# A change to a kernel

A Trainium2 kernel in raw Bass. Each change is traced through the code before it is run; then its result is given, and at the end why.

## The inputs

From the reference program:

~~~python
kernel_name = 'mk_adj_ffn_d2_adj_r2_2b304d'
~~~

The reference program's inputs, by name, type and shape:

~~~text
x: float32 [8192, 128]
adj: int32 [8192, 8192]
L0_gnn_W: float32 [128, 128]
L0_gnn_a: float32 [256, 1]
L0_ffn_W_gat: float32 [128, 16]
L0_ffn_att_src: float32 [4, 4]
L0_ffn_att_dst: float32 [4, 4]
L0_ffn_b_gat: float32 [16]
L0_ffn_ln_gamma: float32 [16]
L0_ffn_ln_beta: float32 [16]
L0_ffn_W1: float32 [4, 128, 256]
L0_ffn_b1: float32 [4, 256]
L0_ffn_W2: float32 [4, 256, 128]
L0_ffn_b2: float32 [4, 128]
L0_ffn_edge_index: int32 [2, 524288]
L1_gnn_W1: float32 [128, 128]
L1_gnn_b1: float32 [128]
L1_gnn_W2: float32 [128, 128]
L1_gnn_Ww: float32 [1, 128]
L1_gnn_bw: float32 [1]
L1_ffn_router_w: float32 [8, 128]
L1_ffn_w1: float32 [8, 341, 128]
L1_ffn_w2: float32 [8, 128, 341]
L1_ffn_w3: float32 [8, 341, 128]
~~~

## The kernel

This version passes the check below. Parts that the changes do not touch are left out, as marked.

~~~python
import math
from contextlib import ExitStack
import concourse.bass as bass
from concourse import mybir
ALU = mybir.AluOpType
ACT = mybir.ActivationFunctionType
AX = mybir.AxisListType
F32 = mybir.dt.float32
BF16 = mybir.dt.bfloat16
I32 = mybir.dt.int32
U16 = mybir.dt.uint16
U8 = mybir.dt.uint8
FP8 = mybir.dt.float8e4
P = 128
BANK = 512
EPS = 1e-5
LOW = 1e30
CW = 1024
REACH = 20.0
STEEP = 50.0
# ... lines 21 to 26 stand in the diff
    def __init__(self, eng, sem):
        self.eng, self.sem, self.n = eng, sem, 0
    def __call__(self, ins):
        self.n += 1
        ins.then_inc(self.sem, 1)
        self.eng.wait_ge(self.sem, self.n)
class Phase:
# ... lines 34 to 43 left out
    def sbuf(self, name, shape, dtype=F32):
        return self.stack.enter_context(self.nc.sbuf_tensor(f"{self.tag}_{name}", shape, dtype))
    def psum(self, name, shape, dtype=F32):
        return self.stack.enter_context(self.nc.psum_tensor(f"{self.tag}_{name}", shape, dtype))
    def sem(self, name):
        sem = self.nc.alloc_semaphore(f"{self.tag}_{name}")
        self.taken.append(sem.num)
        return sem
    def sems(self, *names):
        return [self.sem(n) for n in names]
def norm_whole(nc, dve, step, X, Y, work, small, rsqrt_ready, sqrt_done, width):
    T = X.shape[1]
# ... lines 56 to 66 left out
def make_identity(nc, ident):
    with Phase(nc, "id") as ph:
        zeroed, made = ph.sems("zeroed", "made")
        with nc.Block() as block:
            @block.gpsimd
            def _(pool):
                nc.gpsimd.memset(ident[:], 0.0).then_inc(zeroed, 1)
                pool.wait_ge(zeroed, 1)
                nc.gpsimd.affine_select(out=ident[:], in_=ident[:], compare_op=ALU.not_equal, fill=1.0, base=0,
                                        pattern=[[-1, P]], channel_multiplier=1).then_inc(made, 1)
                pool.wait_ge(made, 1)
def project_edges(nc, ident, x, X, W_gat, att_src, att_dst, XT, tab, rows):
    N, D = x.shape
    T = N // P
# ... lines 81 to 83 left out
    HE = W_gat.shape[1]
    NH, NE = att_src.shape
    with Phase(nc, "pj1") as ph:
# ... lines 87 to 94 left out
        w_in, exp_ok, var_ok, sqrt_ok, rstd_ok, dve_step, y_ok = ph.sems("w_in", "exp_ok", "var_ok", "sqrt_ok", "rstd_ok", "dve_step", "y_ok")
        xt_ok, xt_out, h_ok, tab_ok, tab_out = ph.sems("xt_ok", "xt_out", "h_ok", "tab_ok", "tab_out")
        x_in = [ph.sem(f"x_in{q}") for q in range(Q)]
# ... lines 98 to 100 left out
        with nc.Block() as block:
            @block.sync
            def _(sp):
                xv = x.rearrange("(t p) d -> p t d", p=P)
                for q in range(Q):
                    sp.dma_start(Y[:, quarter(q), :], xv[:, quarter(q), :]).then_inc(x_in[q], 16)
                sp.dma_start(Wg[:], W_gat).then_inc(w_in, 16)
                for k, v in enumerate((att_src, att_dst)):
                    sp.dma_start(att[:, k, :], v.rearrange("(o h) e -> o (h e)", o=1).to_broadcast([P, HE])).then_inc(w_in, 16)
                sp.wait_ge(tab_ok, 1)
                sp.dma_start(tab.rearrange("(t p) c -> p t c", p=P), rows[:]).then_inc(tab_out, 16)
                sp.wait_ge(tab_out, 16)
# ... lines 113 to 152 left out
            def _(act):
                for q in range(Q):
                    nc.scalar.activation(E[:, quarter(q), :], X[:, quarter(q), :], ACT.Exp).then_inc(exp_ok, 1)
                for q in range(Q):
                    act.wait_ge(var_ok, q + 1)
                    nc.scalar.activation(rstd[:, quarter(q)], var[:, quarter(q)], ACT.Sqrt).then_inc(sqrt_ok, 1)
                    act.wait_ge(rstd_ok, q + 1)
                    for t in range(q * QT, (q + 1) * QT):
                        ins = nc.scalar.activation(Y[:, t, :], X[:, t, :], ACT.Identity, bias=shift[:, t:t + 1], scale=rstd[:, t:t + 1])
                        if t % 4 == 3:
                            ins.then_inc(y_ok, 1)
                    for g in range(q * QT // 4, (q + 1) * QT // 4):
                        act.wait_ge(xt_ok, g + 1)
                        nc.scalar.copy(XT[:, 4 * g:4 * g + 4, :], PS[:, g % 4, :].rearrange("p (t d) -> p t d", t=4)).then_inc(xt_out, 1)
# ... lines 167 to 187 left out
def adjacency_rows(adj):
    return adj.rearrange("(q t p) (c w) -> q c t p w", t=4, p=P, w=CW)
def sort_and_project(nc, ident, edge_index, N, rec, plan, ctl, repeat,
                     x, W, a, H, stored_rows, WD, srow, scol, dcol, low, levels, adj, packed_adj, weights):
    E = edge_index.shape[1]
    CE = E // P
    NF = N // P
    GC = 8
    GB = 64
# ... lines 197 to 203 left out
    T, D = H.shape[1], H.shape[2]
    G = T // 4
    assert T * D == 2 * CE and CE >= 4 * 4 * D
    with Phase(nc, "sort") as ph:
        partB = ph.sbuf("partB", [P, CE], BF16)
        recs = ph.sbuf("recs", [P, CE + 2 * GC, 3], I32)
        value = ph.sbuf("value", [P, P, GC], BF16)
# ... lines 211 to 213 left out
        partC, offC = both[:, 0, :], both[:, 1, :]
        with Phase(nc, "pack") as pk:
# ... lines 216 to 229 left out
            src_in, dst_in, made, z_ok, step_p, dve_step, cnt_ok, tot_ok = pk.sems(
                "src_in", "dst_in", "made", "z_ok", "step_p", "dve_step", "cnt_ok", "tot_ok")
            packed, node_ok, recs_set = pk.sems("packed", "node_ok", "recs_set")
# ... lines 233 to 251 left out
            BLOCKS, RT = T // 4, 4
            KB = CW // P
            groups = [(q, 0, EARLY) for q in range(BLOCKS)] + [(0, EARLY, 3), (0, EARLY + 3, KB - EARLY - 3)]
            unit = [(k, q, c0 + c, c, c == n - 1) for k, (q, c0, n) in enumerate(groups) for c in range(n)]
            UNITS = len(unit)
            ends = [u for u in range(UNITS) if unit[u][4]]
            left = [len(groups[k::2]) for k in range(2)]
            RAW = [spare[:, o:o + CW].bitcast(I32) for o in [k * CW for k in range(4)] + [CE + k * CW for k in range(1, 4)]]
            raw_bits = [r.bitcast(FP8).rearrange("p (w k) -> p w k", k=4) for r in RAW]
            NR = len(RAW)
            PKW = EARLY * KB * WORDS
            PKD = [word[:, 2 * T + k * (PKW // 2):2 * T + (k + 1) * (PKW // 2)].bitcast(U16) for k in range(2)]
            assert 2 * T + PKW <= CW and EARLY == 3
            BP = pk.psum("bp", [P, 2, BANK])
            room_ok, word_ok, weights_ok, eaten, emptied = pk.sems("room_ok", "word_ok", "weights_ok", "eaten", "emptied")
# ... lines 267 to 269 left out
            raw_in = [pk.sem(f"raw_in{k}") for k in range(NR)]
            pk_out = [pk.sem(f"pk_out{k}") for k in range(2)]
# ... lines 272 to 278 left out
            ST = pk.psum("st", [P, BANK])
            w_in, last_in, wt_ok, wt_out, wa_ok, wa_out, eps_ok, summed, mean_ok, measured, std_ok, rstd_ok, h_ok = pk.sems(
                "w_in", "last_in", "wt_ok", "wt_out", "wa_ok", "wa_out", "eps_ok", "summed", "mean_ok", "measured", "std_ok", "rstd_ok", "h_ok")
            t_ok, t_out, d_ok, scol_ok, s_turned, s_rows, s_out, ext_ok, ext_turned, diag_ok, all_ok = pk.sems(
                "t_ok", "t_out", "d_ok", "scol_ok", "s_turned", "s_rows", "s_out", "ext_ok", "ext_turned", "diag_ok", "all_ok")
            x_in = [pk.sem(f"x_in{k}") for k in range(4)]
            h_out = [pk.sem(f"h_out{k}") for k in range(2)]
            HC = CE // 2
# ... lines 287 to 290 left out
            with nc.Block() as block:
                @block.sync
                def _(sp):
                    ev = edge_index.rearrange("k (p c) -> k p c", p=P)
                    rows = adjacency_rows(adj)
                    sp.dma_start(src, ev[0]).then_inc(src_in, 16)
                    sp.dma_start(Wt, W).then_inc(w_in, 16)
                    for k in range(2):
                        sp.dma_start(a2[:, k:k + 1], a[k * D:(k + 1) * D, :]).then_inc(w_in, 16)
                    sp.dma_start(Wlast, W[D - 1:D, :].to_broadcast([P, D])).then_inc(last_in, 16)
                    sp.dma_start(dst, ev[1]).then_inc(dst_in, 16)
                    sp.wait_ge(room_ok, 1)
                    for s in range(UNITS * RT):
                        q, c, t = unit[s // RT][1], unit[s // RT][2], s % RT
                        if s >= NR:
                            sp.wait_ge(eaten, s - NR + 1)
                        sp.dma_start(RAW[s % NR], rows[q, c, t]).then_inc(raw_in[s % NR], 16)
                @block.gpsimd
                def _(pool):
# ... lines 310 to 326 left out
                    def keep(some):
                        for k in some:
                            q, c0, n = groups[k]
                            pool.wait_ge(emptied, ends[k] + 1)
                            pool.dma_start(packed_adj[q, :, c0 * KB * WORDS:(c0 + n) * KB * WORDS],
                                           PKD[k % 2][:, 0:n * KB * WORDS]).then_inc(pk_out[k % 2], 16)
# ... lines 333 to 336 left out
                    for k in range(2):
                        pool.wait_ge(pk_out[k], 16 * left[k])
                @block.vector
                def _(dve):
# ... lines 341 to 352 left out
                    nc.vector.tensor_scalar(weights[:], of_word[:], lane[:, 1:2].bitcast(F32), None, ALU.mult).then_inc(weights_ok, 1)
# ... lines 354 to 465 left out
                def _(act):
                    xv = x.rearrange("(g t p) d -> g p t d", p=P, t=4)
                    def load(u):
                        act.dma_start(XR[:, u % 4], xv[u % G]).then_inc(x_in[u % 4], 16)
                    def empty(some):
                        for u in some:
                            k, c = unit[u][0], unit[u][3]
                            act.wait_ge(eaten, RT * (u + 1))
                            if c == 0 and k >= 2:
                                act.wait_ge(pk_out[k % 2], 16 * (k // 2))
                            nc.scalar.copy(PKD[k % 2][:, c * KB * WORDS:(c + 1) * KB * WORDS], BP[:, u % 2, 0:KB * WORDS]).then_inc(emptied, 1)
# ... lines 477 to 501 left out
                    for g in range(G + 1):
# ... lines 503 to 511 left out
                        if g:
# ... lines 513 to 515 left out
                            nc.scalar.copy(XT[(g - 1) % 2], TP[:, (g - 1) % 2, :].rearrange("p (t d) -> p t d", t=4)).then_inc(t_out, 1)
# ... lines 517 to 526 left out
                    nc.scalar.copy(srows, ST[0:T, 0:P]).then_inc(s_rows, 1)
# ... lines 528 to 533 left out
                    for k in range(2):
                        act.wait_ge(pk_out[k], 16 * left[k])
# ... lines 536 to 538 left out
                    nc.scalar.copy(recs[:, 0:CE, 0], S[1][:]).then_inc(recs_set, 1)
# ... lines 540 to 542 left out
                def _(pe):
# ... lines 544 to 554 left out
                    def pack(some):
                        for u in some:
                            if u >= 2:
                                pe.wait_ge(emptied, u - 1)
                            for t in range(RT):
                                s = u * RT + t
                                pe.wait_ge(raw_in[s % NR], 16 * (s // NR + 1))
                                for k in range(KB):
                                    o = k * WORDS + t * (WORDS // 4)
                                    ins = nc.tensor.matmul(BP[:, u % 2, o:o + WORDS // 4], raw_bits[s % NR][:, k * P:(k + 1) * P, 0], weights[:],
                                                           start=True, stop=True)
                                ins.then_inc(eaten, 1)
# ... lines 567 to 583 left out
                    pack(range(AMID, AFTER))
                    pe.wait_ge(scol_ok, 1)
                    nc.tensor.transpose(ST[0:T, 0:P], scol[:], ident[:]).then_inc(s_turned, 1)
                    pe.wait_ge(ext_ok, 1)
                    nc.tensor.transpose(MS[0:2, 0:P], ext[:], ident[:]).then_inc(ext_turned, 1)
                    pack(range(AFTER, UNITS))
                    pe.wait_ge(diag_ok, 1)
                    nc.tensor.matmul(MS[:, P:P + 2], one2, diag[:], start=True, stop=True).then_inc(all_ok, 1)
        with Phase(nc, "bucket") as pb:
            OFC = [pb.sbuf(f"OFC{k}", [P, NF, GC], BF16) for k in range(2)]
            OPC = [pb.sbuf(f"OPC{k}", [P, P, GC], BF16) for k in range(2)]
# ... lines 595 to 603 stand in the diff
            mosti = pb.sbuf("mosti", [P, 2], I32)
# ... lines 605 to 610 stand in the diff
            same_hot, same_counted, same_ok, zero_ok, made, cleared, empty_ok, dve_step, held_ok, base_ok, rounds_ok, placed = pb.sems(
                "same_hot", "same_counted", "same_ok", "zero_ok", "made", "cleared", "empty_ok", "dve_step", "held_ok", "base_ok", "rounds_ok", "placed")
            fill_out, plan_out, pool_step, rows_in, passed = pb.sems("fill_out", "plan_out", "pool_step", "rows_in", "passed")
            COUNT, EDGE = 3, 13
            slots = rec.rearrange("(p c) k -> p c k", p=P)
            with nc.Block() as block:
                @block.gpsimd
                def _(pool):
                    nc.gpsimd.iota(tile_no[:], pattern=[[1, NF], [0, GB]], base=0, channel_multiplier=0,
                                   allow_small_or_imprecise_dtypes=True).then_inc(made, 1)
                    nc.gpsimd.memset(empty[:, :, 0], P).then_inc(empty_ok, 1)
                    nc.gpsimd.memset(empty[:, :, 1], 0).then_inc(empty_ok, 1)
                    nc.gpsimd.memset(keep[:], 1.0).then_inc(pool_step, 1)
# ... lines 624 to 629 stand in the diff
                    sp.wait_ge(cleared, 1)
                    sp.dma_start(plan[:, CE:CE + 2 * GC, :], recs[:, CE:CE + 2 * GC, :]).then_inc(plan_out, 16)
                    sp.wait_ge(empty_ok, 2)
                    sp.wait_ge(rounds_ok, 1)
                    fills = sp.value_load(ctl[0:1, 4:5], min_val=1, max_val=(1 << LOGC) // (FILL * NF))
                    with sp.Fori(0, fills) as i:
                        sp.dma_start(slots[:, bass.ds(i * (FILL * NF), FILL * NF), :], empty[:]).then_inc(fill_out, 16)
                    groups = sp.value_load(ctl[0:1, 2:3], min_val=1, max_val=CE // GB)
                    with sp.Fori(0, groups) as i:
                        sp.wait_ge(placed, i + 1)
                        sp.sem_inc(passed, 1)
                        sp.dma_start(plan[:, bass.ds(i * GB, GB), :], recs[:, bass.ds(i * GB, GB), :]).then_inc(plan_out, 16)
                    filled = sp.snap(fills * 16)
                    stored = sp.snap(groups * 16 + 16)
# ... lines 644 to 649 left out
                def _(dve):
                    same_groups = dve.value_load(ctl[0:1, 3:4], min_val=1, max_val=HC // GC)
                    groups = dve.value_load(ctl[0:1, 2:3], min_val=1, max_val=CE // GB)
                    nc.vector.memset(zero[:], 0.0).then_inc(zero_ok, 1)
                    step = LoopSteps(dve, dve_step)
                    step.now(nc.vector.memset(held[:], 0.0))
                    dve.wait_ge(made, 2)
                    def hots(out, i):
# ... lines 658 to 673 stand in the diff
                    step.now(nc.vector.tensor_copy(D1[:, :, 0], BASE[:, 0, 0:NF]))
                    step.now(nc.vector.tensor_reduce(most[:, 0:1], BASE[:, 1, 0:NF], AX.X, ALU.max))
                    step.now(nc.vector.tensor_scalar(most[:, 1:2], most[:, 0:1], float(P * LEAST), float(P - 1), ALU.max, ALU.add))
                    step.now(nc.vector.tensor_copy(mosti[:, 0:1], most[:, 1:2]))
# ... lines 678 to 683 left out
                    with dve.Fori(0, groups) as i:
                        step = LoopSteps(dve, dve_step, first + 8 + i * EDGE)
                        cols = bass.ds(i * GB, GB)
                        step.now(hots(D1[:, :, 1:GB + 1], i))
                        step.now(nc.vector.tensor_tensor_scan(ST[:].rearrange("p t c -> p (t c)"), keep[:].rearrange("p t c -> p (t c)"),
                                                              D1[:].rearrange("p t c -> p (t c)"), 0.0, ALU.mult, ALU.add))
                        step.now(nc.vector.tensor_copy(D1[:, :, 0], ST[:, :, GB]))
                        step.now(nc.vector.tensor_tensor(ST[:, :, 1:GB + 1], ST[:, :, 1:GB + 1], D1[:, :, 1:GB + 1], ALU.mult))
                        step.now(nc.vector.tensor_reduce(rank[:], ST[:, :, 1:GB + 1].rearrange("p t c -> p c t"), AX.X, ALU.add))
                        step.now(nc.vector.tensor_scalar(ri[:, 0, :], rank[:], -1.0, 0.0, ALU.add, ALU.max))
                        dve.sem_inc(passed, 1)
                        step.now(nc.vector.tensor_copy(ri[:, 1, :], partB[:, cols]))
                        step.now(nc.vector.tensor_scalar(ri[:, 2, :], ri[:, 0, :], P - 1, LOGC, ALU.bitwise_and, ALU.logical_shift_left))
                        step.now(nc.vector.tensor_scalar(ri[:, 3, :], ri[:, 0, :], LOGP, LOGF, ALU.logical_shift_right, ALU.logical_shift_left))
                        step.now(nc.vector.tensor_tensor(ri[:, 2, :], ri[:, 2, :], ri[:, 3, :], ALU.bitwise_or))
                        step.now(nc.vector.tensor_scalar(ri[:, 3, :], ri[:, 1, :], LOGF, 28, ALU.logical_shift_right, ALU.logical_shift_left))
                        step.now(nc.vector.tensor_tensor(ri[:, 2, :], ri[:, 2, :], ri[:, 1, :], ALU.bitwise_or))
# ... lines 701 to 706 stand in the diff
                    dve.wait_ge(rows_in, 16)
                    nc.vector.memset(H[:, :, D - 1], 1.0).then_inc(held_ok, 1)
                    dve.wait_ge(held_ok, 3)
                @block.tensor
                def _(pe):
# ... lines 712 to 720 stand in the diff
                            for c in range(GC):
                                ins = nc.tensor.matmul(HISTC[:, 0:NF], OPC[b][:, :, c], OFC[b][:, :, c], start=False, stop=False, skip_group_check=True)
                            ins.then_inc(same_counted, 1)
                    nc.tensor.matmul(HISTC[:, 0:NF], zero[:], zero[:, 0:NF], start=False, stop=True, skip_group_check=True).then_inc(same_ok, 1)
def scatter_records(nc, pool, ph, rec, plan, ctl):
    HC = 8
    GROUP = 2 * HC
    LAST = rec.shape[0] - 1
    ahead = ph.sbuf("ahead", [P, GROUP, 3], I32)
    part = [ph.sbuf(f"part{h}", [P, HC, 3], I32) for h in range(2)]
    ahead_in, copied, passed = ph.sem("ahead_in"), ph.sem("part_copied"), ph.sem("scat_passed")
    scat = [ph.sem(f"scat{h}") for h in range(2)]
    groups = pool.value_load(ctl[0:1, 0:1], min_val=2, max_val=(plan.shape[1] - GROUP) // GROUP)
    pool.dma_start(ahead[:], plan[:, 0:GROUP, :]).then_inc(ahead_in, 16)
    def group(i):
        pool.wait_ge(ahead_in, i * 16 + 16)
        pool.sem_inc(passed, 1)
        for h in range(2):
            if not isinstance(i, int):
                pool.wait_ge(scat[h], i * (16 * HC))
                pool.sem_inc(passed, 1)
            nc.gpsimd.tensor_copy(part[h][:], ahead[:, h * HC:(h + 1) * HC, :]).then_inc(copied, 1)
            pool.wait_ge(copied, 2 * i + h + 1)
            pool.sem_inc(passed, 1)
            if h:
                pool.dma_start(ahead[:], plan[:, bass.ds((i + 1) * GROUP, GROUP), :]).then_inc(ahead_in, 16)
# ... lines 747 to 759 left out
def one_hots_across(nc, off_hot, part_hot, value, off, part, NF, GC):
    return (nc.vector.tensor_tensor(off_hot[:], value[:, 0:NF, :], off.unsqueeze(1).to_broadcast([P, NF, GC]), ALU.is_equal),
            nc.vector.tensor_tensor(part_hot[:], value[:], part.unsqueeze(1).to_broadcast([P, P, GC]), ALU.is_equal))
def top_two(nc, step, score, left, sel, best, free):
    NE = score.shape[2]
    T = score.shape[1]
# ... lines 766 to 777 left out
def edge_gates(nc, ident, rec, tab, rows, ctl, repeat, b_gat, ln_gamma, ln_beta, G, XT, W1, b1, W2, b2, y, YB, y_in):
    N, TW = tab.shape
    NE = G.shape[2]
    HE = b_gat.shape[0]
    NH = HE // NE
    T = N // P
    VW = NH + HE
    CK = 16
# ... lines 786 to 797 left out
    with Phase(nc, "gat") as ph:
# ... lines 799 to 807 left out
        with Phase(nc, "pre") as pp:
# ... lines 809 to 814 left out
            dve_step, ext_ok, turned, diag_ok, all_ok = pp.sems("dve_step", "ext_ok", "turned", "diag_ok", "all_ok")
# ... lines 816 to 845 left out
                def _(pe):
                    pe.wait_ge(ext_ok, 1)
                    nc.tensor.transpose(PS[0:2 * NH, 0, 0:P], ext[:], ident[:]).then_inc(turned, 1)
                    pe.wait_ge(diag_ok, 1)
                    nc.tensor.matmul(PS[:, 1, 0:2 * NH], one8[:], diag[:], start=True, stop=True).then_inc(all_ok, 1)
        with Phase(nc, "edges") as pr:
# ... lines 852 to 857 left out
            VP = [pr.sbuf(f"VP{k}", [P, CK, 3, VW], BF16) for k in range(2)]
# ... lines 859 to 888 left out
            level_ok, oh_ok, turned, oht_ok, lk_ok, lk_read, z_ok, w_ok, gt_read, vp_ok, sc_ok, acc_ok = pr.sems(
                "level_ok", "oh_ok", "turned", "oht_ok", "lk_ok", "lk_read", "z_ok", "w_ok", "gt_read", "vp_ok", "sc_ok", "acc_ok")
            dve_step, node_ok, node_exp, passed, counted, last_in, id_ok = pr.sems(
                "dve_step", "node_ok", "node_exp", "passed", "counted", "last_in", "id_ok")
            w_in, b2_clear, b2_in, b2_ok, h_ok, hid_ok, y_ok, y_used = pr.sems(
                "w_in", "b2_clear", "b2_in", "b2_ok", "h_ok", "hid_ok", "y_ok", "y_used")
            y_out = [pr.sem(f"y_out{e}") for e in range(NE)]
            rc_in = [pr.sem(f"rc_in{k}") for k in range(RG)]
            gt_in = [pr.sem(f"gt_in{k}") for k in range(2)]
# ... lines 898 to 907 left out
            with nc.Block() as block:
                @block.sync
                def _(sp):
                    def load(first, g, k):
                        sp.wait_ge(gt_read, k + 1)
                        sp.sem_inc(passed, 1)
                        sp.dma_start(RC[g][:], rv[:, first, :]).then_inc(rc_in[g], 16)
# ... lines 915 to 942 left out
                def _(pool):
                    nc.gpsimd.iota(node_no[:], pattern=[[1, P]], base=0, channel_multiplier=0,
                                   allow_small_or_imprecise_dtypes=True).then_inc(counted, 1)
                    rounds = rounds_of(pool)
                    n = levels_of(pool)
                    with pool.Fori(0, n) as l:
                        off = begin(pool, l)
                        with pool.Fori(0, rounds) as r:
                            for g in range(RG):
                                pool.wait_ge(gt_read, (off + r) * RG + g + 3)
                                pool.sem_inc(passed, 1)
                                pool.wait_ge(rc_in[g], (off + r) * 16 + 16)
                                pool.sem_inc(passed, 1)
                                for c in range(CK):
                                    pool.indirect_dma_start(GT[g % 2][:, c, :], None, tab,
                                                            bass.IndirectOffsetOnAxis(ap=RC[g][:, c, 1:2], axis=0)).then_inc(gt_in[g % 2], 16)
# ... lines 959 to 1084 left out
                def _(act):
# ... lines 1086 to 1091 left out
                    def turned_hots(k):
                        act.wait_ge(lk_ok, k + 1)
                        act.sem_inc(passed, 1)
                        for h in range(2):
                            act.wait_ge(turned, k * 2 + h + 1)
                            act.sem_inc(passed, 1)
                            nc.scalar.copy(OHT[:, h * HK:(h + 1) * HK, :].rearrange("p c e -> p (c e)"), TB[h][:]).then_inc(oht_ok, 1)
# ... lines 1099 to 1107 left out
                    def leave(l, q, u, e):
# ... lines 1109 to 1112 left out
                        nc.scalar.copy(YS[e], YP[:]).then_inc(y_used, 1)
# ... lines 1114 to 1216 left out
        with Phase(nc, "nodes") as pc:
# ... lines 1218 to 1225 left out
            dve_step, var_ok, sqrt_ok, top_ok, top_exp = pc.sems("dve_step", "var_ok", "sqrt_ok", "top_ok", "top_exp")
            with nc.Block() as block:
                @block.sync
                def _(sp):
                    for j in range(len(YB)):
                        sp.dma_start(YB[j][:], y[1 + j * NE:1 + (j + 1) * NE].rearrange("e p c -> p e c")).then_inc(y_in[j], 16)
# ... lines 1232 to 1252 left out
                def _(act):
                    act.wait_ge(var_ok, 1)
                    nc.scalar.activation(small[:, 1, :], small[:, 2, :], ACT.Sqrt).then_inc(sqrt_ok, 1)
                    act.wait_ge(top_ok, 1)
                    nc.scalar.activation(g2[:, 1, :], g2[:, 1, :], ACT.Exp).then_inc(top_exp, 1)
MOST_LEVELS = 1 << 18
class LoopSteps:
    def __init__(self, eng, sem, base=0):
        self.eng, self.sem, self.base, self.n = eng, sem, base, 0
    def __call__(self, ins):
        self.n += 1
        ins.then_inc(self.sem, 1)
        return self.base + self.n
    def now(self, ins):
        self.eng.wait_ge(self.sem, self(ins))
def attend_leaky(nc, adj, adjT, H, WD, srow, scol, dcol, low, levels, prop, ident, packed_adj, weights, beside):
    D = prop.shape[2]
    T = prop.shape[1] - 4
    N = T * P
    D1 = D + 1
    RT = 4
    R = RT * P
    NB = N // R
    JB = CW // P
    C = T // JB
# ... lines 1278 to 1294 stand in the diff
        PK = ph.sbuf("packed", [P, T, WORDS], U16)
        AT = [ph.sbuf(f"turned{b}", [P, JP, R], U8) for b in range(2)]
        RL = [ph.sbuf(f"rl{b}", [P, 2, R]) for b in range(NBUF)]
        PT = [ph.sbuf(f"pt{b}", [P, 2, R]) for b in range(NBUF)]
# ... lines 1299 to 1306 left out
        enough = ph.sbuf("enough", [P, T + RT])
        todo = ph.sbuf("todo", [P, T + RT])
        agg = ph.sbuf("agg", [P, R])
        res = ph.sbuf("res", [P, RT, D1])
        st = ph.sbuf("st", [P, 3, RT])
        mean = ph.sbuf("mean", [P, D])
        one = ph.sbuf("one", [P, P])
        BP = ph.psum("bp", [P, LATE, BANK])
        OUT = ph.psum("out", [P, R])
        RES = ph.psum("resp", [P, 2, 2, 256])
        start_ok, sum_ok, sum_out, mean_ok, mean_out, dve_step, passed = ph.sems(
# ... lines 1318 to 1324 stand in the diff
        raw_rows = adjacency_rows(adj)
        bits = [AD[b][:].bitcast(FP8).rearrange("p (w k) -> p w k", k=4) for b in range(NR)]
        words = PK[:].rearrange("p j w -> p (j w)")
        planes = [AT[b][:].rearrange("p j r -> p (j r)").bitcast(U16).rearrange("p (j t b w) -> p j t b w", j=JP, t=RT, b=8) for b in range(2)]
        START, AT_LEVEL, IN_BODY = 2, 8, 9
        def nested(eng, level_start, body, level_end):
            n = eng.value_load(levels[0:1, 0:1], min_val=1, max_val=MOST_LEVELS)
            with eng.Fori(0, n) as l:
                if level_start is not None:
                    level_start(l)
                with eng.Fori(0, NB) as i:
                    body(l, i, l * NB + i, l * (NB + 1) + i)
# ... lines 1337 to 1339 left out
        with nc.Block() as block:
            @block.gpsimd
            def _(pool):
                beside(pool, ph)
            @block.sync
            def _(sp):
                def row(i):
                    return srow[bass.ds(i * R, R), :].rearrange("(o c) k -> o (c k)", o=1).to_broadcast([P, R])
# ... lines 1348 to 1354 stand in the diff
                    for s in range(SUB):
                        load(following, q, s)
                        if s == 5:
                            sp.wait_ge(q_ok, e + 2)
                            sp.sem_inc(passed, 1)
                            sp.dma_start(qs[:], row(i + 1)).then_inc(s_in, 16)
# ... lines 1361 to 1368 stand in the diff
                    sp.sem_inc(passed, 1)
                    sp.dma_start(qs[:], row(0)).then_inc(s_in, 16)
                    with sp.Fori(0, NB - 1) as i:
                        body(l, i, i + 1)
                    body(l, NB - 1, 0)
            @block.scalar
            def _(act):
                def level_start(l):
                    act.wait_ge(ev_ok, l + 1)
                    nc.scalar.activation(flat[:], flat[:], ACT.Exp, scale=0.01)
                    nc.scalar.activation(steep[:], ev[:], ACT.Exp, scale=0.99).then_inc(exp_ok, 1)
                    act.wait_ge(q_ok, l * (NB + 1) + 2)
# ... lines 1381 to 1389 left out
                def store(i, q, m):
                    act.wait_ge(unpacked, q * PAIRS + m + 1)
                    act.dma_start(adjT[i, :, m * JP:(m + 1) * JP, :], AT[m % 2][:]).then_inc(stored[m % 2], 16)
                def lift(q, e):
                    act.wait_ge(mult, q * V + NBUF)
                    act.wait_ge(projected, e + 1)
                    nc.scalar.copy(agg[:], OUT[:]).then_inc(agg_out, 1)
# ... lines 1397 to 1415 left out
            def _(dve):
                def level_start(l):
# ... lines 1418 to 1428 left out
                    dve.wait_ge(s_in, l * (16 * (NB + 1)) + 16)
# ... lines 1430 to 1432 left out
                def finish(step, e, rows):
# ... lines 1434 to 1437 left out
                    step.now(nc.vector.tensor_tensor(st[:, 0, :], res[:, :, D], enough[:, rows], ALU.is_gt))
                    step.now(nc.vector.tensor_tensor(st[:, 0, :], st[:, 0, :], todo[:, rows], ALU.mult))
                    step(nc.vector.tensor_tensor(todo[:, rows], todo[:, rows], st[:, 0, :], ALU.subtract))
                    step.now(nc.vector.reciprocal(st[:, 2, :], st[:, 1, :]))
                    step.now(nc.vector.tensor_tensor(st[:, 2, :], st[:, 2, :], st[:, 0, :], ALU.mult))
                    step.now(nc.vector.tensor_tensor(res[:, :, 0:D], res[:, :, 0:D], st[:, 2, :].unsqueeze(2).to_broadcast([P, RT, D]), ALU.mult))
# ... lines 1444 to 1457 stand in the diff
                        ins.then_inc(unpacked, 1)
                def weigh(q, v):
                    dve.wait_ge(unpacked, q * PAIRS + v // VP + 1)
                    dve.wait_ge(relud, q * V + v + 1)
                    dve.wait_ge(mult, q * V + v + 1)
                    nc.vector.scalar_tensor_tensor(out=PT[v % NBUF][:], in0=RL[v % NBUF][:], scalar=1.0,
                                                   in1=AT[v // VP % 2][:, 2 * (v % VP):2 * (v % VP) + 2, :],
                                                   op0=ALU.add, op1=ALU.mult).then_inc(made, 1)
                def body(l, i, q, e):
                    step = LoopSteps(dve, dve_step, START + AT_LEVEL + l * (AT_LEVEL + (NB + 1) * IN_BODY) + i * IN_BODY)
                    for v in range(V):
                        weigh(q, v)
                        for k in range(LATE):
                            if empty_at[k] == v:
                                empty(q, k)
                        if v % VP == 0:
# ... lines 1474 to 1494 left out
                nc.vector.memset(enough[:, 0:RT], 0.0).then_inc(start_ok, 1)
# ... lines 1496 to 1511 left out
            def _(pe):
                def turn(q, s):
                    k, t = divmod(s, RT)
                    if t == 0:
                        pe.wait_ge(emptied, q * LATE + k + 1)
                    pe.wait_ge(in_b[s % NR], q * (16 * SUB // NR) + 16 * (s // NR) + 16)
# ... lines 1518 to 1552 left out
                pe.sem_inc(turned, NR)
                pe.sem_inc(emptied, LATE)
                nested(pe, lambda l: (pe.wait_ge(h_ok, l + 1), pe.sem_inc(passed, 1)), body, lambda l: project(l * (NB + 1) + NB))
def attend_route(nc, ident, adjT, X, F, row_w, dcol, low, levels, router_w, slots, tiles):
    T, D = F.shape[1], F.shape[2]
    N = T * P
    D1 = D + 1
    QT = adjT.shape[3] // P
    JB = 8
    C = T // JB
# ... lines 1563 to 1565 left out
    GB = 2
# ... lines 1567 to 1571 left out
    with Phase(nc, "at1") as ph:
# ... lines 1573 to 1614 left out
        used, fin, dve_step, ev_ok, exp_ok, left_ok, part_ok, split_ok, passed = ph.sems(
            "used", "fin", "dve_step", "ev_ok", "exp_ok", "left_ok", "part_ok", "split_ok", "passed")
        var_ok, sqrt_ok, y_ok, y2_ok, turned, t_out, l_ok, ex_ok, soft_ok, both_ok, rank_ok, routed = ph.sems(
            "var_ok", "sqrt_ok", "y_ok", "y2_ok", "turned", "t_out", "l_ok", "ex_ok", "soft_ok", "both_ok", "rank_ok", "routed")
        table_step = ph.sem("table_step")
        dest_ok, sent, all_sent, rw_in, r_ok, r_out, made, pool_step, count_ok, zeroed = ph.sems(
            "dest_ok", "sent", "all_sent", "rw_in", "r_ok", "r_out", "made", "pool_step", "count_ok", "zeroed")
        in_b = [ph.sem(f"in{b}") for b in range(NBUF)]
        scat = [ph.sem(f"scat{g}") for g in range(GB)]
# ... lines 1624 to 1634 left out
        with nc.Block() as block:
            @block.sync
            def _(sp):
                def body(l, i, q):
                    for g in range(GB):
                        for c in range(C):
                            k = g * C + c
                            sp.wait_ge(used, q * (GB * C) + k + 1)
                            sp.sem_inc(passed, 1)
                            sp.dma_start(MB[c % NBUF][:], adjT[i * GB + g, :, c * JB:(c + 1) * JB, :]).then_inc(in_b[c % NBUF], 16)
                sp.dma_start(rw[:], router_w).then_inc(rw_in, 16)
                sp.wait_ge(made, 1)
                sp.dma_start(slots[NE * REGION:, :].rearrange("(p q) c -> p q c", q=4), zero[:]).then_inc(zeroed, 16)
                nested(sp, None, body)
                sp.wait_ge(count_ok, 1)
                sp.wait_ge(all_sent, 1)
                for e in range(NE):
                    n = sp.value_load(cnti[0:1, 0, e:e + 1], min_val=0, max_val=N)
                    sp.dma_start(slots[bass.ds(n + e * REGION, BANK), :].rearrange("(p q) c -> p q c", q=4), zero[:]).then_inc(zeroed, 16)
                sp.wait_ge(zeroed, 16 * (NE + 1))
# ... lines 1655 to 1687 left out
            def _(pe):
# ... lines 1689 to 1706 left out
                def sums(b, g, route_last, level=None):
                    for c in range(C):
                        pe.wait_ge(in_b[c % NBUF], b * (16 * C // NBUF) + 16 * (c // NBUF + 1))
# ... lines 1710 to 1748 left out
            def _(act):
# ... lines 1750 to 1755 left out
                def body(l, i, q):
                    for g in range(GB):
# ... lines 1758 to 1761 left out
                        nc.scalar.copy(FT[:], OUT[:, g, 0, :].rearrange("p (t d) -> p t d", d=D)).then_inc(t_out, 1)
                        nc.scalar.copy(Y[g][1][:, :, 0:D], Y[g][0][:, :, 0:D]).then_inc(y2_ok, 1)
# ... lines 1764 to 1766 left out
                nc.scalar.copy(rwT[:], OUT[:, 0, 0, 0:NE]).then_inc(r_out, 1)
# ... lines 1768 to 1927 left out
def experts(nc, tag, X, XT, G, hidden, up, down, gate=None, b1=None, b2=None, gates=None, out=None):
    T, D = X.shape[1], X.shape[2]
# ... lines 1930 to 1950 left out
            def _(sp):
                if gate is None:
                    sp.dma_start(b2row[:], b2.rearrange("(o e) d -> o e d", o=1)).then_inc(in_ok, 16)
                    for e in range(NE):
                        for k, (o, n) in enumerate(parts):
                            sp.dma_start(b1col[0:n, e, k:k + 1], b1[e, o:o + n].rearrange("(h o) -> h o", o=1)).then_inc(in_ok, 16)
                if out is not None:
                    ov = out.rearrange("(t p) d -> p t d", p=P)
                    for g in range(NG):
                        sp.wait_ge(y_used, (g + 1) * NE)
                        sp.dma_start(ov[:, g * GT:(g + 1) * GT, :], X[:, g * GT:(g + 1) * GT, :]).then_inc(x_out, 16)
                    sp.wait_ge(x_out, 16 * NG)
# ... lines 1963 to 1997 left out
            def _(act):
                if gate is None:
                    act.dma_start(G[:], gates.rearrange("(t p) e -> p t e", p=P)).then_inc(gates_in, 16)
                    act.wait_ge(in_ok, 16 * n_in)
                with act.Fori(0, NG) as g:
                    for e in range(NE):
                        for k, (o, n) in enumerate(parts):
                            u = e * K + k
                            act.wait_ge(h_ok, g * U + u + 1)
                            if gate is None:
                                nc.scalar.activation(HH[e % 2][k][0:n, :], HP[0:n, u % 2, 0, :], ACT.Gelu,
                                                     bias=b1col[0:n, e, k:k + 1]).then_inc(hid_ok, 1)
                            else:
                                nc.scalar.activation(SL[u % 2][0:n, :], HP[0:n, u % 2, 0, :], ACT.Silu).then_inc(silu_ok, 1)
# ... lines 2012 to 2042 left out
def experts_routed(nc, ident, X, F, hidden, weights, slots, tiles, y, out):
    T, D = X.shape[1], X.shape[2]
    N = T * P
# ... lines 2046 to 2056 left out
    with Phase(nc, "ex1") as ph:
# ... lines 2058 to 2064 left out
        to = [ph.sbuf(f"to{b}", [P, GT], I32) for b in range(B)]
# ... lines 2066 to 2069 left out
        turned, xs_ok, h_ok, silu_ok, hid_ok, y_ok, ys_ok, meta_ok, passed, x_out = ph.sems(
            "turned", "xs_ok", "h_ok", "silu_ok", "hid_ok", "y_ok", "ys_ok", "meta_ok", "passed", "x_out")
# ... lines 2072 to 2076 left out
        with nc.Block() as block:
            @block.sync
            def _(sp):
                def load(j, b):
                    r = sp.value_load(tiles[0:1, 1, j], min_val=0, max_val=MOST)
                    sp.dma_start(SL[b][:], slots[bass.ds(r, BANK), :].rearrange("(p q) c -> p q c", q=GT)).then_inc(sl_in[b], 16)
# ... lines 2083 to 2161 left out
            def _(act):
# ... lines 2163 to 2166 left out
                def copy(j, b):
                    act.wait_ge(turned, j + 1)
                    nc.scalar.copy(XS[b][:], TP[:]).then_inc(xs_ok, 1)
# ... lines 2170 to 2214 left out
            def _(pool):
                pool.sem_inc(sent, B)
                with pool.Fori(0, NI) as i:
                    for b in range(B):
                        pool.wait_ge(ys_ok, i * B + b + 2)
                        pool.sem_inc(passed, 1)
                        for q in range(GT):
                            pool.indirect_dma_start(y, bass.IndirectOffsetOnAxis(ap=to[b][:, q:q + 1], axis=0),
                                                    YS[b][:, q, :], None, bounds_check=2 * N - 1, oob_is_err=False).then_inc(y_out[b], 16)
                        pool.wait_ge(y_out[b], 64 * i + 64)
                        pool.sem_inc(sent, 1)
def combine_project(nc, ident, X, F, G, y, YB, y_in, w1, w2, w3, wts, row_w, dcol, low, levels, W1, b1, W2, Ww, bw):
    T, D = X.shape[1], X.shape[2]
# ... lines 2228 to 2239 left out
    with Phase(nc, "cmb") as ph:
        raw = [ph.sbuf(f"raw{b}", [P, 2, K1, D]) for b in range(2)]
# ... lines 2242 to 2262 left out
        raw_in = [ph.sem(f"raw_in{b}") for b in range(2)]
# ... lines 2264 to 2272 left out
            def _(pool):
                for b in range(2):
                    ins = nc.gpsimd.memset(wrow[b][:], 0.0)
                ins.then_inc(clear_ok, 1)
# ... lines 2277 to 2451 left out
def graph_network(nc, x, adj, L0_gnn_W, L0_gnn_a, L0_ffn_W_gat, L0_ffn_att_src, L0_ffn_att_dst, L0_ffn_b_gat,
# ... lines 2453 to 2455 left out
    N, D = x.shape
    T = N // P
    NE0, NE1 = L0_ffn_W1.shape[0], L1_ffn_w1.shape[0]
    HID1 = L1_ffn_w1.shape[1]
    NH, HE = L0_ffn_att_src.shape[0], L0_ffn_b_gat.shape[0]
# ... lines 2461 to 2464 left out
    packed_adj = dram("packed_adj", (T // 4, P, T * WORDS), U16)
# ... lines 2466 to 2475 left out
    with Phase(nc, "top") as top:
# ... lines 2477 to 2486 left out
        weights = top.sbuf("weights", [P, WORDS // 4], BF16)
# ... lines 2488 to 2490 left out
        X = wide[:, 4:, :]
# ... lines 2492 to 2498 left out
        with Phase(nc, "f0") as ph:
            XT = F
            rows = ph.sbuf("rows", [P, T, HE + 2 * NH])
# ... lines 2502 to 2519 left out
    for name, value in inputs.items():
# ... lines 2521 to 2527 left out
~~~

## The check

Each version is built for the chip and then run in the instruction-level simulator with its race detector on. The run must end, and the outputs must be finite and agree with the reference within bounds. A version can fail by a data race, a semaphore race, a deadlock, NaN or inf, wrong values, a read of memory that it has not written, or a refusal by the build. The simulator fills memory that was never written with NaN and refuses most reads of bytes that still belong to an earlier tile. The race detector takes semaphore waits and drains, with what follows from them, as order. Queue order serves between TensorE's matmuls and transposes, except in the row-tile case below; on another engine it does not order a compute instruction's write after an earlier compute instruction's read, whatever the distance. It also counts as data races, when nothing orders them, two engines on one PSUM bank and 32-partition quadrant, reads included; two matmuls from different row tiles of one tiling mode into one bank and quadrant; and two Pool instructions in which different Q7 cores both read or both write the same 16 partitions, the cores being counted from each operand's start partition. A wait on an engine's compute instruction covers its earlier compute instructions. Most reads of SBUF or PSUM bytes last written under another tensor's name are refused, padding included.

## Change 1, to the kernel above

~~~diff
--- before.py
+++ after.py
@@ -21,6 +21,7 @@
 FLAT = 5000.0
 BYTE_ONE = 2.0 ** -9
 EARLY = 3
+TAKEN = 5
 WORDS = 32
 LEVEL = 60.0
 class Chain:
@@ -595,9 +596,9 @@
             zero = pb.sbuf("zero", [P, P], BF16)
             tile_no = pb.sbuf("tile_no", [P, NF, GB], BF16)
             keep = pb.sbuf("keep", [P, NF, GB + 1], BF16)
-            hot = pb.sbuf("hot", [P, NF, GB], BF16)
             D1 = pb.sbuf("D1", [P, NF, GB + 1])
             ST = pb.sbuf("ST", [P, NF, GB + 1])
+            hot = ST[:].rearrange("p t c -> p (t c)").bitcast(BF16)[:, 0:NF * GB].rearrange("p (t c) -> p t c", t=NF)
             some = pb.sbuf("some", [P, NF])
             held = pb.sbuf("held", [P, NF])
             most = pb.sbuf("most", [P, 2])
@@ -605,6 +606,17 @@
             rank = pb.sbuf("rank", [P, GB])
             ri = pb.sbuf("ri", [P, 4, GB], I32)
             empty = pb.sbuf("empty", [P, FILL * NF, 2], I32)
+            NRB, RT, KB, MORE = 8, 4, CW // P, TAKEN - EARLY
+            BLOCKS = T // RT
+            RAW = [pb.sbuf(f"raw{k}", [P, CW], I32) for k in range(NRB)]
+            raw_bits = [r[:].bitcast(FP8).rearrange("p (w k) -> p w k", k=4) for r in RAW]
+            PKD = [pb.sbuf(f"pkd{k}", [P, MORE * KB * WORDS], U16) for k in range(2)]
+            BP = pb.psum("bp", [P, 2, BANK])
+            UNITS = (BLOCKS - 1) * MORE
+            FIRST = 5
+            eaten, emptied = pb.sems("eaten", "emptied")
+            raw_in = [pb.sem(f"raw_in{k}") for k in range(NRB)]
+            pk_out = [pb.sem(f"pk_out{k}") for k in range(2)]
             HC = CE // 2
             HISTC = pb.psum("histc", [P, BANK])
             BASE = pb.psum("base", [P, 2, BANK])
@@ -624,6 +636,28 @@
                     pool.wait_ge(pool_step, 1)
                     nc.gpsimd.memset(keep[:, :, 0], 0.0).then_inc(made, 1)
                     nc.gpsimd.memset(recs[:, :, 2], 0).then_inc(cleared, 1)
+                    for j in range(BLOCKS - 1):
+                        pool.wait_ge(emptied, (j + 1) * MORE)
+                        pool.dma_start(packed_adj[j + 1, :, EARLY * KB * WORDS:TAKEN * KB * WORDS], PKD[j % 2][:]).then_inc(pk_out[j % 2], 16)
+                    for k in range(2):
+                        pool.wait_ge(pk_out[k], 16 * len(range(k, BLOCKS - 1, 2)))
+                @block.scalar
+                def _(act):
+                    rows = adjacency_rows(adj)
+                    def load(s):
+                        u, t = divmod(s, RT)
+                        act.dma_start(RAW[s % NRB][:], rows[1 + u // MORE, EARLY + u % MORE, t]).then_inc(raw_in[s % NRB], 16)
+                    for s in range(NRB):
+                        load(s)
+                    for u in range(UNITS):
+                        for s in range(u * RT, (u + 1) * RT):
+                            act.wait_ge(eaten, s + 1)
+                            if s + NRB < UNITS * RT:
+                                load(s + NRB)
+                        j, c = divmod(u, MORE)
+                        if c == 0 and j >= 2:
+                            act.wait_ge(pk_out[j % 2], 16 * (j // 2))
+                        nc.scalar.copy(PKD[j % 2][:, c * KB * WORDS:(c + 1) * KB * WORDS], BP[:, u % 2, 0:KB * WORDS]).then_inc(emptied, 1)
                 @block.sync
                 def _(sp):
                     sp.dma_start(H[:], stored_rows).then_inc(rows_in, 16)
@@ -658,16 +692,11 @@
                         return nc.vector.tensor_tensor(out, tile_no[:], partB[:, bass.ds(i * GB, GB)].unsqueeze(1).to_broadcast([P, NF, GB]), ALU.is_equal)
                     with dve.Fori(0, groups) as i:
                         step = LoopSteps(dve, dve_step, 1 + i * COUNT)
-                        step.now(hots(hot[:], i))
-                        step.now(nc.vector.tensor_reduce(some[:], hot[:], AX.X, ALU.add))
+                        step.now(hots(hot, i))
+                        step.now(nc.vector.tensor_reduce(some[:], hot, AX.X, ALU.add))
                         step.now(nc.vector.tensor_tensor(held[:], held[:], some[:], ALU.add))
                         assert step.n == COUNT
                     dve.sem_inc(held_ok, 1)
-                    with dve.Fori(0, same_groups) as i:
-                        for b in range(2):
-                            dve.wait_ge(same_counted, 2 * i + b + 1)
-                            cols = bass.ds(i * GC + b * HC, GC)
-                            one_hots_across(nc, OFC[b], OPC[b], value, offC[:, cols], partC[:, cols], NF, GC)[1].then_inc(same_hot, 1)
                     first = dve.snap(groups * COUNT + 1)
                     step = LoopSteps(dve, dve_step, first)
                     dve.wait_ge(base_ok, 1)
@@ -701,6 +730,11 @@
                         step.now(nc.vector.tensor_tensor(recs[:, cols, 2], ri[:, 2, :], ri[:, 3, :], ALU.bitwise_or))
                         dve.sem_inc(placed, 1)
                         assert step.n == EDGE
+                    with dve.Fori(0, same_groups) as i:
+                        for b in range(2):
+                            dve.wait_ge(same_counted, 2 * i + b + 1)
+                            cols = bass.ds(i * GC + b * HC, GC)
+                            one_hots_across(nc, OFC[b], OPC[b], value, offC[:, cols], partC[:, cols], NF, GC)[1].then_inc(same_hot, 1)
                     dve.wait_ge(same_ok, 1)
                     nc.vector.tensor_copy(repeat[:], HISTC[:, 0:NF]).then_inc(held_ok, 1)
                     dve.wait_ge(held_ok, 2)
@@ -712,9 +746,23 @@
                     same_groups = pe.value_load(ctl[0:1, 3:4], min_val=1, max_val=HC // GC)
                     pe.wait_ge(zero_ok, 1)
                     nc.tensor.matmul(HISTC[:, 0:NF], zero[:], zero[:, 0:NF], start=True, stop=False, skip_group_check=True).then_inc(same_counted, 2)
+                    def pack(some):
+                        for u in some:
+                            if u >= 2:
+                                pe.wait_ge(emptied, u - 1)
+                            for t in range(RT):
+                                s = u * RT + t
+                                pe.wait_ge(raw_in[s % NRB], 16 * (s // NRB + 1))
+                                for k in range(KB):
+                                    o = k * WORDS + t * (WORDS // 4)
+                                    ins = nc.tensor.matmul(BP[:, u % 2, o:o + WORDS // 4], raw_bits[s % NRB][:, k * P:(k + 1) * P, 0], weights[:],
+                                                           start=True, stop=True)
+                                ins.then_inc(eaten, 1)
+                    pack(range(FIRST))
                     pe.wait_ge(held_ok, 1)
                     nc.tensor.matmul(BASE[:, 0, 0:NF], tri[:], held[:], start=True, stop=True)
                     nc.tensor.matmul(BASE[:, 1, 0:NF], ones[:], held[:], start=True, stop=True).then_inc(base_ok, 1)
+                    pack(range(FIRST, UNITS))
                     with pe.Fori(0, same_groups) as i:
                         for b in range(2):
                             pe.wait_ge(same_hot, 2 * i + b + 1)
@@ -1278,17 +1326,18 @@
     LIFT = 1
     PROJECT = 4
     NBUF = 4
-    NR = 10
+    NR = 12
     PAIRS = 4
     V = T // 2
     JP = T // PAIRS
     VP = V // PAIRS
-    LATE = C - EARLY
+    LATE = C - TAKEN
     SUB = LATE * RT
     KW = JB * WORDS
+    HALF = 4 * KW
     assert VP == 8 and SUB % NR == 0 and CW // P == JB
     turn_at = [s * (V - 4) // SUB for s in range(SUB)]
-    empty_at = [max(turn_at[RT * k + RT - 1] + 5, (EARLY + k) // 2 * VP) for k in range(LATE)]
+    empty_at = [max(turn_at[RT * k + RT - 1] + 5, (TAKEN + k) // 2 * VP) for k in range(LATE)]
     assert max(empty_at) < V and len(set(empty_at)) == LATE
     with Phase(nc, "at0") as ph:
         AD = [ph.sbuf(f"adj{b}", [P, CW], I32) for b in range(NR)]
@@ -1318,7 +1367,7 @@
             "start_ok", "sum_ok", "sum_out", "mean_ok", "mean_out", "dve_step", "passed")
         turned, relud, made, mult, agg_out, projected, res_out, ev_ok, exp_ok, q_ok, q_out = ph.sems(
             "turned", "relud", "made", "mult", "agg_out", "projected", "res_out", "ev_ok", "exp_ok", "q_ok", "q_out")
-        emptied, unpacked, pk_in = ph.sems("emptied", "unpacked", "pk_in")
+        emptied, unpacked, pk_in, pk2_in = ph.sems("emptied", "unpacked", "pk_in", "pk2_in")
         h_ok, low_ok, s_in = ph.sems("h_ok", "low_ok", "s_in")
         in_b = [ph.sem(f"in{b}") for b in range(NR)]
         stored = [ph.sem(f"stored{b}") for b in range(2)]
@@ -1348,7 +1397,7 @@
                 def load(i, q, s):
                     sp.wait_ge(turned, q * SUB + s + 1)
                     sp.sem_inc(passed, 1)
-                    c, t = EARLY + s // RT, s % RT
+                    c, t = TAKEN + s // RT, s % RT
                     sp.dma_start(AD[s % NR][:], raw_rows[i, c, t]).then_inc(in_b[s % NR], 16)
                 def body(l, i, following):
                     q, e = l * NB + i, l * (NB + 1) + i
@@ -1361,8 +1410,13 @@
                         if s == 8:
                             sp.wait_ge(unpacked, q * PAIRS + 2)
                             sp.sem_inc(passed, 1)
-                            sp.dma_start(words[:, 0:EARLY * KW], packed_adj[following, :, 0:EARLY * KW]).then_inc(pk_in, 16)
-                sp.dma_start(words, packed_adj[0]).then_inc(pk_in, 16)
+                            sp.dma_start(words[:, 0:HALF], packed_adj[following, :, 0:HALF]).then_inc(pk_in, 16)
+                        if s == 11:
+                            sp.wait_ge(unpacked, q * PAIRS + 3)
+                            sp.sem_inc(passed, 1)
+                            sp.dma_start(words[:, HALF:TAKEN * KW], packed_adj[following, :, HALF:TAKEN * KW]).then_inc(pk2_in, 16)
+                sp.dma_start(words[:, 0:HALF], packed_adj[0, :, 0:HALF]).then_inc(pk_in, 16)
+                sp.dma_start(words[:, HALF:], packed_adj[0, :, HALF:]).then_inc(pk2_in, 16)
                 n = sp.value_load(levels[0:1, 0:1], min_val=1, max_val=MOST_LEVELS)
                 with sp.Fori(0, n) as l:
                     sp.wait_ge(q_ok, l * (NB + 1) + 1)
@@ -1444,14 +1498,16 @@
                     step.now(nc.vector.tensor_tensor(prop[:, rows, :], prop[:, rows, :], res[:, :, 0:D], ALU.add))
                 def empty(q, k):
                     dve.wait_ge(turned, q * SUB + RT * (k + 1) + NR)
-                    nc.vector.tensor_copy(words[:, (EARLY + k) * KW:(EARLY + k + 1) * KW], BP[:, k, 0:KW]).then_inc(emptied, 1)
+                    nc.vector.tensor_copy(words[:, (TAKEN + k) * KW:(TAKEN + k + 1) * KW], BP[:, k, 0:KW]).then_inc(emptied, 1)
                 def unpack(q, m, b):
                     if b == 0:
                         dve.wait_ge(stored[m % 2], q * (8 * PAIRS) + 16 * (m // 2) + 16)
-                        if m * JB * 2 < EARLY * JB:
+                        if m < 2:
                             dve.wait_ge(pk_in, q * 16 + 16)
-                        if 2 * m + 2 > EARLY:
-                            dve.wait_ge(emptied, q * LATE + 2 * m + 2 - EARLY)
+                        elif 2 * m < TAKEN:
+                            dve.wait_ge(pk2_in, q * 16 + 16)
+                        if 2 * m + 2 > TAKEN:
+                            dve.wait_ge(emptied, q * LATE + 2 * m + 2 - TAKEN)
                     ins = nc.vector.tensor_scalar(planes[m % 2][:, :, :, b, :], PK[:, m * JP:(m + 1) * JP, :].rearrange("p j (t w) -> p j t w", t=RT), b, 0x0101,
                                                   ALU.logical_shift_right, ALU.bitwise_and)
                     if b == 7:
~~~

### Trace

1. Hunks in order.
- Constant `TAKEN = 5`.
- Bucket phase: `hot` becomes a BF16 view of `ST`. New are `RAW` (8), `PKD` (2), PSUM `BP` (2 banks) and `eaten`, `emptied`, `raw_in`, `pk_out`.
- Pool stores to `packed_adj`; a new scalar block loads and empties.
- Vector: the `same_groups` loop moves behind the edge loop.
- Tensor: `pack(range(FIRST))` and `pack(range(FIRST, UNITS))`.
- `attend_leaky`: `NR` 12, `LATE = C - TAKEN`, `HALF`, semaphore `pk2_in`, load chunk `TAKEN + s // RT`, a second DMA at `s == 11`, split initial load, new `unpack` and `empty` offsets.

2. Sizes. `VP == 8` gives V = 32 and T = 64, and `CW // P` gives JB = 8, so C = 8. LATE = 3, SUB = 12, and `SUB % NR == 0` holds. `turn_at` is 0,2,4,7,9,11,14,16,18,21,23,25. `empty_at` is max(12,16) = 16, max(21,24) = 24 and max(30,24) = 30: distinct and below 32. The asserts hold.

3. Is `hot` read under a foreign name? It is a bitcast of `ST` itself, 64*64*2 = 8192 of 16640 bytes. `step.now(hots(hot, i))` writes it before the reduce, and every step waits. The scan later rewrites all of `ST` before `ST[:, :, GB]` is read. This closes.

4. Bucket packing, 15 blocks of 2 chunks: UNITS = 30, 120 loads. Loads s = 0..7 fill `RAW`; load 8 follows `act.wait_ge(eaten, 1)`, so buffer 0 has been consumed. PE waits `raw_in[s % NRB]` for 16 at s = 0, 32 at s = 8, and 240 at s = 119 (119 // 8 = 14). Each next load on a semaphore follows PE's `eaten`, which follows PE's earlier wait, so no increments mix. The last load is s = 119, and PE waits for it.

5. `BP` banks: unit 2 waits `emptied` 1, so bank 0 is drained before PE rewrites it. ScalarE copies bank u%2 after `eaten` 4(u+1). Every matmul uses `start=True` over its own columns and nothing accumulates later, so the bit clearing over a bank that the Trainium skill's PSUM page describes does no harm. HISTC and BASE are separate tensors of one and two whole banks, so the open HISTC group keeps its bits.

6. `PKD`: j = 0 and 1 fill both buffers. At j = 2 ScalarE waits `pk_out[0]` for 16. Pool issues the store of j after `emptied` 2(j+1). At the end pool waits 16*8 and 16*7, matching 15 stores. All four new semaphore groups in this phase finish with a waiter.

7. Does the moved loop deadlock? PE packs five units, which need only ScalarE, then waits `held_ok` 1, which VectorE gives after the counting loop. VectorE waits `base_ok`, runs the edge loop, then makes hots. PE packs the rest and waits `same_hot`. `same_counted` starts at 2, so waits 1, 2, then 3 after the first count match. `held_ok` still rises afterwards. No cycle exists. `weights` was written in the earlier phase.

8. Operands: fp8 stationary by BF16 moving, and a ScalarE PSUM to U16 SBUF copy, have the same forms as the pack phase. Space grows by 32 KiB + 2 KiB less 8 KiB in bucket and 8 KiB in `attend_leaky`; the enclosing allocations are left out, so no total can be formed.

9. `attend_leaky` loads. `turned` begins at 12. Load (q, s) waits q*12+s+1, meaning the previous turn of buffer s is complete. PE's `in_b` wait is q*16+16. `emptied` begins at 3; for q = 1, m = 2 waits 3+1 and m = 3 waits 3+3, matching empties k = 0 and k = 2 of q = 0. These counts agree.

10. Are the words overwritten while being read? `empty` of c = 5 runs at v = 16 behind `weigh`, whose `unpacked` wait is q*4+3, so m = 2 has completed. c = 6 and 7 run at 24 and 30 behind q*4+4. The DMA of c 0..3 waits q*4+2, and the DMA of c = 4 waits q*4+3. At q = 0, m = 3 has no `pk2_in` wait, yet VectorE already passed the one at m = 2. This closes.

11. Who waits for each `pk2_in` increment? The initial load is met by `unpack(0, 2, 0)` at 16. The DMA issued in trip q at `s == 11` is met in trip q+1 at (q+1)*16+16. In the last level `body(l, NB - 1, 0)` still issues it with following = 0. `pk2_in` is a new name, so every line that uses it is in the diff, and the only wait is in `unpack` with m = 2.

12. Does some `unpack` run m = 2 of a trip beyond the last? `weigh(q, 0)` needs q*4+1, and `empty_at` places c = 5 at v = 16 with m = 2 already done. This fits unpacking one group ahead, so the last trip would reach m = 0 of the following block. That would consume the last `pk_in`, whose old DMA had just this waiter. It would not reach m = 2. The loop lines are left out, but m = 2 one trip ahead is impossible inside trip q: its words c = 5 are only emptied at v = 16, and AT has two buffers.

13. Consequence: the last 16 increments of `pk2_in`, and the write of words c = 4, have no waiter. Can a later DMA from the same engine cover them? The Trainium skill's DMA page says completion is not FIFO per issuing engine, and the completion semaphore is the ordering a kernel has. The SP stream ends without a wait. `Phase` records `taken` semaphores, which points to clearing and reuse on exit; the exit lines are left out. A clear of `pk2_in` there is unordered with that increment. Reuse of PK's bytes in the next phase would also be unordered.

14. Weighing. The bucket side closes: its riskiest access, the `RAW` reload, is held by `act.wait_ge(eaten, s + 1)`. The loose end is the final prefetch on `pk2_in`, present on every schedule. The clear at phase end would precede any reuse of the bytes, so a semaphore race is the likely first report. Doubt remains because the phase's exit is unseen.

Verdict before the run: it fails with a semaphore race (chance of passing: 36 in 100).

### Result

The version failed with a semaphore race.

~~~text
SemaphoreRace: Pool (I-7164) clears semaphore 121:at0_pk2_in from 272 to 0 but is not ordered after these increments of it, which may then land after it:
  SP (I-5908) (incremented it to 272)
~~~

## Trying a fix

Steps 11 to 13 found this fault. `at0_pk2_in` reaches 272 = 16 + 16 * 16, with NB = 16 and one level: SP's last `s == 11` prefetch adds the final 16, the only waiter stops at 256, and Pool's clear is unordered. SP must wait for the full count after its level loop.

~~~diff
--- before.py
+++ after.py
@@ -1426,4 +1426,5 @@
                         body(l, i, i + 1)
                     body(l, NB - 1, 0)
+                sp.wait_ge(pk2_in, sp.snap(n * (16 * NB) + 16))
             @block.scalar
             def _(act):
~~~

The wait counts the initial load and all NB prefetches of each of n levels, so both the last increment and its write into `words` come before SP leaves the block and before Pool's clear. No deadlock arises: the last prefetch needs only `unpacked` at q*4+3. The register arithmetic follows the form of `stored`. The message names one semaphore, so a later fault could have been hidden; `in_b` and `pk_in` appear to have their waiters. Chance of passing: 87 in 100.

The patched version passed the check.

The run confirms that SP's wait for the full count orders the last increment before the clear; the patched version was not run on a chip. The patch cures the fault and keeps the whole change. It gives up only the overlap of SP's exit with the last prefetch. VectorE could make the same wait after its level loop. That `pk_in` has its waiter is a guess at the left-out unpacking loop; the pass is consistent with it.

## Why change 1 failed

The deciding rule comes from the message: a clear must be ordered after every earlier increment. The Trainium skill's DMA page agrees that only the full completion count shows that a transfer has landed.

Before the change no `pk2_in` existed. The one prefetch per trip used `pk_in`, whose last increment VectorE likely consumes by unpacking m = 0 one trip ahead; that loop is left out.

On a chip nothing orders the two either, but much work follows the prefetch, so whether the increment would ever land late is not run.

The trace in hindsight. Step 13 decided it, resting on steps 11 and 12. Step 12 guessed at the left-out unpacking loop, and step 13 inferred the clear from `taken` because the exit lines are left out. The message settles the clear and the unordered increment. The silence about `pk_in` fits the guess of one group ahead. The unordered write into `words` noted in step 13 is ordered by the added wait. The pass of the patched version also supports the closures of steps 2 to 7, 9 and 10 under this check, and shows that the space left open in step 8 sufficed.

To carry over. When a prefetch is split onto a new semaphore, compare the last increment with the last wait: a consumer that stops before the final prefetch leaves it unordered with the clear at phase end, unless another wait for the full count, or something else that orders the increment, comes before that clear.
